# A change to a kernel

A Trainium2 kernel in raw Bass. Each change is traced through the code before it is run; then its result is given, and at the end why.

## The inputs

The reference program's inputs, by name, type and shape:

~~~text
x: float32 [3125, 256]
src: int32 [50000]
dst: int32 [50000]
edge_weight: float32 [50000]
L0_gnn_W_static: float32 [3, 64, 64]
L0_gnn_b_static: float32 [3, 64]
L0_gnn_W1: float32 [256, 128]
L0_gnn_b1: float32 [128]
L0_gnn_W2: float32 [128, 64]
L0_gnn_b2: float32 [64]
L0_gnn_W_aggr: float32 [256, 256]
L0_gnn_b_aggr: float32 [256]
L0_ffn_gate_w: float32 [256, 8]
L0_ffn_gate_b: float32 [8]
L0_ffn_w1: float32 [8, 256, 1024]
L0_ffn_b1: float32 [8, 1024]
L0_ffn_w2: float32 [8, 1024, 256]
L0_ffn_b2: float32 [8, 256]
L1_gnn_W1: float32 [256, 256]
L1_gnn_b1: float32 [256]
L1_gnn_W2: float32 [256, 256]
L1_gnn_b2: float32 [256]
L1_gnn_gamma: float32 [256]
L1_gnn_beta: float32 [256]
L1_ffn_gamma: float32 [256]
L1_ffn_beta: float32 [256]
L1_ffn_Wr: float32 [256, 8]
L1_ffn_br: float32 [8]
L1_ffn_W1: float32 [8, 256, 512]
L1_ffn_b1: float32 [8, 512]
L1_ffn_W2: float32 [8, 512, 256]
L1_ffn_b2: float32 [8, 256]
~~~

## The kernel

This version passes the check below. Parts that the changes do not touch are left out, as marked.

~~~python
from contextlib import ExitStack, contextmanager
import concourse.bass as bass
from concourse import mybir
F32 = mybir.dt.float32
BF16 = mybir.dt.bfloat16
F16 = mybir.dt.float16
I32 = mybir.dt.int32
U32 = mybir.dt.uint32
ALU = mybir.AluOpType
ACT = mybir.ActivationFunctionType
AX = mybir.AxisListType
N, D, E = 3125, 256, 50000
P = 125
T = N // P
NB = T * T
EC = E // P
C0 = 64
# ... lines 18 to 23 left out
        self.engine, self.semaphore, self.count = engine, semaphore, 0
# ... lines 25 to 29 left out
def unique(name):
    _uses[name] = _uses.get(name, 0) + 1
    return f"{name}_{_uses[name]}"
# ... lines 33 to 35 left out
    def sem(name):
        sems.append(nc.alloc_semaphore(name=unique(name)))
        return sems[-1]
# ... lines 39 to 44 left out
J = 18
# ... lines 46 to 55 left out
def move(engine, out, in_, done):
    for lo, hi in PARTS:
        engine.dma_start(out[lo:hi], in_[lo:hi]).then_inc(done, 16)
def sort_edges(nc, g):
    ROWS, B = E // P, 4
    Q = ROWS // B
    S2, C = T + 1, P + 1
    JT = J * T
    SIX = 6
    SRC, DST, W0, SRC_TILE, DST_TILE = 0, 1, 2, 5, 6
    with stage(nc) as (ctx, sem):
        sb = lambda n, s, d: ctx.enter_context(nc.sbuf_tensor(unique(n), s, d))
        bank = [ctx.enter_context(nc.psum_tensor(unique(f"bank_a{k}"), [128, 512], F32)) for k in range(8)]
        ids_i, w = sb("ids_i", [Q, 2, B * P], I32), sb("w_a", [Q, B * P], F32)
        ids, part = sb("ids", [Q, 2, B * P], F32), sb("part_a", [Q, 2, B * P], F32)
# ... lines 71 to 75 left out
        first, wanted = sb("first", [Q, T], F32), sb("wanted_a", [Q, J, T], F32)
# ... lines 77 to 84 left out
        counts, placed, total = sb("counts_a", [P, J, T], F32), sb("placed_a", [P, 1], F32), sb("total_a", [1, 2], F32)
        x, stats, small = g.x_in, sb("stats0", [P, T, 6], F32), sb("small0", [P, 4, T], F32)
        rest = sb("left0", [P, T, C0], F32)
        HID, BOTH, CHUNK = 128, D + C0, 5
# ... lines 89 to 91 left out
        skip, both = sb("skip_a", [P, 2 * CHUNK, D], F32), sb("both_a", [P, 2, T, C0], F32)
        dst_in, src_in, w_in, x_in = sem("dst_in"), sem("src_in"), sem("w_in_a"), sem("x_in_a")
# ... lines 94 to 98 left out
        bucket_read, hot_ready, based = sem("bucket_read"), sem("hot_ready_a"), sem("based")
# ... lines 100 to 400 left out
def rank_edges(nc, g):
# ... lines 402 to 405 left out
    with stage(nc) as (ctx, sem):
# ... lines 407 to 412 left out
        ones_nb, before, rest = (scratch([P, P], BF16) for _ in range(3))
# ... lines 414 to 416 left out
        count = [ctx.enter_context(nc.psum_tensor(unique(f"count{b}"), [P, 2, 512], F32)) for b in range(2)]
# ... lines 418 to 422 left out
        with nc.Block() as block:
# ... lines 424 to 444 left out
            def _(act):
                act.wait_ge(edges_in, 48)
                nc.scalar.copy(rec[:, :, 0], tmp).then_inc(w_placed, 1)
# ... lines 448 to 478 left out
                def keep(i, h, first):
                    dve.wait_ge(rank_read, i * G + W * h + W)
                    V.tensor_copy(ranks[:, bass.ds(i * G + W * h, W)], rank[:, W * h:W * h + W]).then_inc(ranks_kept, 1)
                    dve.wait_ge(ranks_kept, i * (G // W) + h + 1)
# ... lines 483 to 505 left out
            def _(pe):
                pe.wait_ge(consts, 3)
                def add(b, what, slot, start=False, inc=None):
                    for c in range(2):
                        mm = nc.tensor.matmul(count[b][:, c, 0:HB], what, hot[:, slot, c, :], start=start,
                                              stop=True, skip_group_check=True)
                    if inc is not None:
                        mm.then_inc(inc, 1)
# ... lines 514 to 527 left out
                nc.tensor.transpose(p_row[0:1, 0:P], most, g.ident[0:P, 0:P]).then_inc(row_done, 1)
def clear_graph(nc, g):
    with stage(nc) as (ctx, sem):
        zero = ctx.enter_context(nc.sbuf_tensor(unique("zero_h"), [P, NB], F32))
        zero16 = zero[:].bitcast(BF16)
        zeroed, stored = sem("zeroed_h"), sem("stored_h")
        with nc.Block() as block:
            @block.vector
# ... lines 536 to 541 stand in the diff
            def _(sp):
                sp.wait_ge(zeroed, 1)
                for t in range(T):
                    for c in range(N // NB):
                        at = slice(t * P, (t + 1) * P), slice(c * NB, (c + 1) * NB)
                        sp.dma_start(g.weights[at[0], at[1]], zero[:]).then_inc(stored, 16)
                        sp.dma_start(g.high[at[0], at[1]], zero16[:, 0:NB]).then_inc(stored, 16)
                sp.wait_ge(stored, 2 * 16 * T * (N // NB))
# ... lines 550 to 555 stand in the diff
    nc.scalar.activation(out, value, ACT.Sqrt).then_inc(done, 1)
def inverse_root(nc, dve, step, value, rooted, tmp, done):
# ... lines 558 to 563 left out
def layer_norm(nc, dve, step, x, xn, stats, small, rows_done, var_ready, rstd_ready, scale=None, shift=None,
               halfway=None):
    V = nc.vector
    one = lambda a, t: a[:, bass.ds(t, 1), :].rearrange("p a k -> p (a k)")
    FEW = 5
    with dve.Fori(0, T // FEW) as m:
        for u in range(FEW):
            V.bn_stats(one(stats, m * FEW + u), one(x, m * FEW + u)).then_inc(rows_done, 1)
# ... lines 572 to 579 left out
    V.scalar_tensor_tensor(out=var, in0=var, scalar=1.0 / D, in1=dif, op0=ALU.mult, op1=ALU.add).then_inc(var_ready, 1)
# ... lines 581 to 606 left out
        sb = lambda n, s, d: ctx.enter_context(nc.sbuf_tensor(unique(n), s, d))
        raw = sb("raw_slots", [P, CH, P, 2], F32)
        turned = [ctx.enter_context(nc.psum_tensor(unique(f"turned{k}"), [P, 2, 512], F32)) for k in range(2)]
# ... lines 610 to 612 left out
        whole = g.h[:].rearrange("p t c -> p (t c)")[:, 0:NB]
# ... lines 614 to 616 left out
            def _(sp):
                sp.dma_start(raw[:].rearrange("q c e k -> q c (e k)"),
                             g.slots.rearrange("(c q e) k -> q c (e k)", c=CH, q=P)).then_inc(slots_in, 16)
            @block.tensor
            def _(pe):
                pe.wait_ge(slots_in, 16)
                for k in range(2):
                    for c in range(CH):
                        out = turned[k][:, c // 4, (c % 4) * P:(c % 4 + 1) * P]
                        nc.tensor.transpose(out, raw[:, c, :, k], g.ident[0:P, 0:P]).then_inc(turned_done, 1)
# ... lines 627 to 638 left out
def build_blocks(nc, g):
    R = 2
    C = P + 1
    with stage(nc) as (ctx, sem):
        sb = lambda n, s, d: ctx.enter_context(nc.sbuf_tensor(unique(n), s, d))
        ps = lambda n, s: ctx.enter_context(nc.psum_tensor(unique(n), s, F32))
        hot = sb("hot_b", [P, R, 5 * 4 * C], BF16)
        degs = sb("degs_now", [P, R, 4, 4], BF16)
        turned = sb("countT", [P, R, 4, C], BF16)
        zero = sb("zero_deg", [P, T * 4], BF16)
# ... lines 649 to 666 left out
        with nc.Block() as block:
            @block.vector
            def _(dve):
# ... lines 670 to 688 left out
                def read_dyn(s, count):
                    dve.wait_ge(spread, count * NG)
# ... lines 691 to 693 left out
                def row(s, v, i, first):
                    for j in range(NG):
                        make(s, v, j, first and j < R)
                        if j == 1 and not first:
                            read_dyn(s - 1, s)
                rows(dve, row)
                read_dyn(T - 1, T)
                dve.wait_ge(blocks, T * NG)
                V.tensor_copy(g.deg[:].rearrange("p t k -> p (t k)"), p_deg[:P, 0:T * 4])
            @block.gpsimd
            def _(pool):
                def row(s, v, i, first):
                    for j in range(NG):
                        n, r, k = s * NG + j, (v * NG + j) % R, GROUPS[j]
                        if not (first and j < R):
                            pool.wait_ge(blocks, n - R + 1)
                        nc.gpsimd.tensor_copy(degs[:, r, 0:k, :], marks(s, j)[:, 4 * k:12 * k].rearrange(
                            "p (f u z) -> p u f z", f=4, z=2)[:, :, :, 0]).then_inc(degs_ready, 1)
                rows(pool, row)
# ... lines 713 to 726 stand in the diff
                    nc.scalar.copy(strip[:, r, 0:k, :], p_cw[r][:, 0:k, C:C + P]).then_inc(ev_w, 1)
                rows(act, lambda s, v, i, first: [evacuate(s, v, i, j, first and j < R) for j in range(NG)])
            @block.sync
            def _(sp):
                def row(s, v, i, first):
                    for j in range(NG):
                        n, r, k, lo = s * NG + j, (v * NG + j) % R, GROUPS[j], BASES[j] * P
                        sp.wait_ge(ev_w, n + 1)
                        for p0, p1 in PARTS:
                            sp.dma_start(g.weights[bass.ds(s * P + p0, p1 - p0), lo:lo + k * P],
                                         strip[p0:p1, r, 0:k, :].rearrange("p u e -> p (u e)")).then_inc(strip_out[r], 16)
                rows(sp, row)
                for r in range(R):
                    sp.wait_ge(strip_out[r], (T * NG + 1 - r) // R * 32)
            @block.tensor
            def _(pe):
# ... lines 743 to 745 left out
                def products(s, v, j, fresh):
                    n, r, k = s * NG + j, (v * NG + j) % R, GROUPS[j]
                    now = hot[:, r, 0:5 * k * C].rearrange("p (f u e) -> p f u e", f=5, u=k)
# ... lines 749 to 781 left out
                def row(s, v, i, first):
                    for j in range(NG):
                        n = s * NG + j
                        products(s, v, j, first and j < R)
                        if j == 0 and not first:
                            spread_group(1 - v, NG - 1, n - 1, None)
                        elif j > 0:
                            spread_group(v, j - 1, n - 1, s if j == 1 and not first else None)
# ... lines 790 to 792 left out
QUADS = [(t, min(4, T - t)) for t in range(0, T, 4)]
def turn_tiles(nc, pe, rows, width, psum, ident, wait_free, turned, rows_done=None, before=0,
               then=None):
    n = 0
    for t0, k in QUADS:
        if rows_done is not None:
            pe.wait_ge(rows_done, before + t0 + k)
        for lo in range(0, width, 128):
# ... lines 801 to 812 left out
def static_messages(nc, g):
    CHUNK = 5
    with stage(nc) as (ctx, sem):
        sb = lambda n, s, d: ctx.enter_context(nc.sbuf_tensor(unique(n), s, d))
# ... lines 817 to 821 left out
        NM = T // CHUNK
        at = lambda m: slice(m * CHUNK, (m + 1) * CHUNK)
        order = [(m, n - 2 * m) for n in range(2 * NM + 1) for m in range(NM) if 0 <= n - 2 * m < 3]
        lefts = [k for k in order if k[1] > 0]
        with nc.Block() as block:
            @block.sync
            def _(sp):
                move(sp, scaled, g.both[:, 0], product_in)
                sp.dma_start(g.b_static[:], g.L0_gnn_b_static[None, :, :].to_broadcast([P, 3, C0])).then_inc(rest_in, 16)
                sp.dma_start(g.w_static[:], g.L0_gnn_W_static.rearrange("k i o -> i k o")).then_inc(rest_in, 16)
                sp.dma_start(g.b2[:], g.L0_gnn_b2[None, :].to_broadcast([P, C0])).then_inc(rest_in, 16)
                move(sp, g.h, g.both[:, 1], rest_in)
                sp.wait_ge(rest_in, 80)
            @block.scalar
            def _(act):
                root(nc, act, g.dinv_s[:], rooted[:], deg_ready, root_done)
                def part(m, k):
                    if k == 0:
                        act.wait_ge(scaled_ready, m + 1)
                    else:
                        act.wait_ge(left_ready, lefts.index((m, k)) + 1)
                    nc.scalar.copy(g.parts[0][:, at(m), k, :], scaled[:, at(m), :]).then_inc(part_ready, 1)
# ... lines 844 to 846 left out
            def _(dve):
# ... lines 848 to 852 left out
                def start(m):
                    whole, own, dinv = scaled[:, at(m), :], g.own[:, at(m), :], g.dinv_s[:, at(m), None].to_broadcast(shape)
                    V.tensor_tensor(whole, whole, dinv, ALU.mult).then_inc(scaled_ready, 1)
                    dve.wait_ge(scaled_ready, m + 1)
                    V.tensor_tensor(own, whole, dinv, ALU.mult).then_inc(own_done, 1)
                def subtract(m, k):
                    dve.wait_ge(part_ready, order.index((m, k - 1)) + 1)
# ... lines 860 to 868 left out
                dve.wait_ge(own_done, NM)
                V.tensor_tensor(g.own[:], g.own[:], g.b_static[:, 0:1, :].to_broadcast([P, T, C0]),
                                ALU.add).then_inc(own_done, 1)
                dve.wait_ge(own_done, NM + 1)
def clear_rows(nc, pool, zero, out, cleared, done):
    nc.gpsimd.memset(zero[:], 0.0).then_inc(cleared, 1)
    pool.wait_ge(cleared, 1)
    rows = out.rearrange("(p n d) -> p n d", p=P, d=zero.shape[1])
    n = rows.shape[1]
    for lo in range(0, n, 10):
# ... lines 879 to 886 stand in the diff
        ps = lambda n: [ctx.enter_context(nc.psum_tensor(unique(f"{n}{b}"), [128, 512], F32)) for b in range(2)]
        summed, h_now = sb("summed", [P, 2, 2, C0], F32), sb("h_now", [P, 2, C0], F32)
        hT, scaled, left = sb("hT_s", [C0, 2, P], F32), sb("scaled_s", [P, 2, C0], F32), sb("left_s", [P, C0], F32)
        p_agg, p_turn, p_mul = ps("p_agg"), ps("p_turn_s"), ps("p_mul_s")
# ... lines 891 to 902 stand in the diff
        with nc.Block() as block:
            @block.gpsimd
            def _(pool):
                if i == 0:
                    nc.gpsimd.tensor_tensor(g.h[:], g.h[:], g.b2[:, None, :].to_broadcast([P, T, C0]), ALU.add).then_inc(cleared, 1)
# ... lines 908 to 914 stand in the diff
                def aggregate(d, b):
# ... lines 916 to 922 stand in the diff
                def multiply(n, b):
                    pe.wait_ge(turn_read, n + 1)
                    if again(n):
                        pe.wait_ge(scaled_ready, n - 1)
                    nc.tensor.matmul(p_mul[b][0:P, 0:C0], hT[:, b, :], g.w_static[:, i + 1, :], start=True,
                                     stop=True).then_inc(multiplied, 1)
                def turn(n, b):
                    pe.wait_ge(h_ready, n + 1)
                    if again(n):
                        pe.wait_ge(turn_read, n - 1)
                    nc.tensor.transpose(p_turn[b][0:C0, 0:P], h_now[:, b, :], g.ident[0:P, 0:P]).then_inc(h_turned, 1)
# ... lines 934 to 942 stand in the diff
            def _(act):
                def scale(n, b):
                    act.wait_ge(multiplied, n + 1)
                    if again(n):
                        act.wait_ge(split_step, (n - 1) * SPLIT)
                    nc.scalar.activation(scaled[:, b, :], p_mul[b][0:P, 0:C0], ACT.Copy,
                                         scale=g.dinv_s[:, bass.ds(n, 1)]).then_inc(scaled_ready, 1)
                def take_turned(n, b):
                    act.wait_ge(h_turned, n + 1)
                    if again(n):
                        act.wait_ge(multiplied, n - 1)
                    nc.scalar.copy(hT[:, b, :], p_turn[b][0:C0, 0:P]).then_inc(turn_read, 1)
                def body(d, b):
                    if within(d - 2):
# ... lines 957 to 964 stand in the diff
                def update(d, b):
                    dve.wait_ge(aggregated, d + 1)
                    V.tensor_reduce(summed[:, b, 0, :], p_agg[b][0:P, 0:3 * C0].rearrange("p (k c) -> p c k", k=3), AX.X,
                                    ALU.add).then_inc(agg_read, 1)
                    dve.wait_ge(agg_read, d + 1)
                    V.scalar_tensor_tensor(out=summed[:, b, 1, :], in0=summed[:, b, 0, :],
# ... lines 971 to 983 stand in the diff
                        c[0] += 1
# ... lines 985 to 987 left out
                    split3(nc, step, whole, lambda k: after[:, n, k, :], left[:])
                    V.scalar_tensor_tensor(out=g.own[:, n, :], in0=whole, scalar=g.dinv_s[:, n:n + 1],
                                           in1=g.b_static[:, i + 1, :], op0=ALU.mult, op1=ALU.add).then_inc(split_step, 1)
# ... lines 991 to 1058 stand in the diff
        rec, keyp, rank = sb("rec_x", [P, EC, 2], F32), sb("keyp_x", [P, EC], F32), sb("rank_x", [P, EC], F32)
        low, at = sb("low_x", [P, EC], F32), sb("at_x", [P, EC], U32)
# ... lines 1061 to 1066 left out
            def _(sp):
                sp.dma_start(rec[:].rearrange("p t k -> p (t k)"), g.edge_rec).then_inc(edges_in, 16)
                sp.dma_start(keyp[:], g.edge_key).then_inc(edges_in, 16)
                sp.dma_start(rank[:], g.edge_rank).then_inc(edges_in, 16)
                sp.wait_ge(blanked, 2)
                sp.dma_start(g.slots.rearrange("(p n) k -> p (n k)", p=P),
                             blank[:].rearrange("p n k -> p (n k)")).then_inc(blank_out, 16)
# ... lines 1074 to 1108 left out
def add_blocks(nc, g):
    with stage(nc) as (ctx, sem):
        sb = lambda n, s, d: ctx.enter_context(nc.sbuf_tensor(unique(n), s, d))
        ps = lambda n: ctx.enter_context(nc.psum_tensor(unique(n), [P, 512], F32))
        src16, dst16, turned = sb("src16_x", [P, P], BF16), sb("dst16_x", [P, P], BF16), sb("turned_x", [P, P], BF16)
# ... lines 1114 to 1118 left out
        p_w, p_c, p_t, p_deg, p_dyn = ps("p_w_x"), ps("p_c_x"), ps("p_t_x"), ps("p_deg_x"), ps("p_dyn_x")
        read, held, hot, product = sem("read_x"), sem("held_x"), sem("hot_x"), sem("product_x")
        turned_ready, dyn_done, updated, stored, chain = (
            sem(k) for k in ("turned_ready_x", "dyn_done_x", "updated_x", "stored_x", "chain_x"))
# ... lines 1123 to 1134 stand in the diff
                    sp.wait_ge(updated, n + 1)
                    sp.sem_inc(held)
                    sp.dma_start(g.weights[at[0], at[1]], weight[:]).then_inc(stored, 16)
                    sp.dma_start(g.high[at[0], at[1]], high[:]).then_inc(stored, 16)
                    sp.wait_ge(stored, (n + 1) * 32)
                    sp.sem_inc(held)
                buckets(sp, body)
            @block.vector
# ... lines 1143 to 1149 stand in the diff
                        ins.then_inc(chain, 1)
                        dve.wait_ge(chain, n * CHAIN + c[0])
                    b = s * T + d
                    V.tensor_copy(lane[:, 0:2], g.slot_ids[:, :, bass.ds(b, 1)].rearrange("p a c -> p (a c)"))
                    V.tensor_copy(xrow[:], g.xparts[:, bass.ds(d, 1), :, :].rearrange("p a k c -> p (a k c)"))
# ... lines 1155 to 1162 left out
                    dve.wait_ge(product, n + 1)
# ... lines 1164 to 1170 stand in the diff
                                                op1=ALU.add))
                    step(V.tensor_tensor(high[:], high[:], carry[:], ALU.add))
                    degree = flat(g.deg[:, bass.ds(d, 1), :])
                    step(V.tensor_tensor(degree, degree, p_deg[:, 0:4], ALU.add))
                    dve.wait_ge(dyn_done, n + 1)
                    step(V.tensor_reduce(v[:, 0:C0], p_dyn[:, 0:3 * C0].rearrange("p (k c) -> p c k", k=3), AX.X, ALU.add))
                    row = flat(g.dyn[:, bass.ds(s, 1), :])
                    step(V.tensor_tensor(row, row, v[:, 0:C0], ALU.add))
                    assert c[0] == CHAIN
                    dve.sem_inc(updated)
# ... lines 1181 to 1187 stand in the diff
                    nc.tensor.matmul(p_t[:, 0:P], dst16[:], src16[:], start=True, stop=True)
                    nc.tensor.matmul(p_deg[:, 0:4], dst16[:], degs[:], start=True, stop=True).then_inc(product, 1)
                    pe.wait_ge(turned_ready, n + 1)
                    nc.tensor.matmul(p_dyn[:, 0:3 * C0], turned[:], xrow[:], start=True, stop=True).then_inc(dyn_done, 1)
                buckets(pe, body)
# ... lines 1193 to 1204 left out
def add_high_counts(nc, g, i):
    rounds = nc.values_load(g.rounds[0:1, 0:1], min_val=1, max_val=2)
    with nc.If(rounds > 1):
        nc.all_engine_barrier()
        with stage(nc) as (ctx, sem):
            high = ctx.enter_context(nc.sbuf_tensor(unique("high_y"), [P, P], BF16))
            part = ctx.enter_context(nc.sbuf_tensor(unique("part_y"), [P, 3 * C0], BF16))
            v = ctx.enter_context(nc.sbuf_tensor(unique("v_y"), [P, C0], F32))
            total = ctx.enter_context(nc.psum_tensor(unique("total_y"), [P, 512], F32))
            read, taken, summed, used, chain, held = sem("read_y"), sem("taken_y"), sem("summed_y"), sem("used_y"), sem("chain_y"), sem("held_y")
# ... lines 1215 to 1218 left out
            with nc.Block() as block:
                @block.sync
                def _(sp):
                    def body(s, d, n):
                        sp.dma_start(high[:], g.high[bass.ds(s * P, P), bass.ds(d * P, P)]).then_inc(read, 16)
                        sp.wait_ge(used, n + 1)
                        sp.sem_inc(held)
                    blocks(sp, body)
                @block.tensor
                def _(pe):
                    def body(s, d, n):
                        pe.wait_ge(read, (n + 1) * 16)
                        pe.wait_ge(taken, n + 1)
                        nc.tensor.matmul(total[:, 0:3 * C0], high[:], part[:], start=True, stop=True).then_inc(summed, 1)
                    blocks(pe, body)
# ... lines 1234 to 1257 left out
def route_first(nc, g, ahead_in):
    with stage(nc) as (ctx, sem):
        sb = lambda n, s, d: ctx.enter_context(nc.sbuf_tensor(unique(n), s, d))
        ps = lambda n: ctx.enter_context(nc.psum_tensor(unique(n), [128, 512], F32))
        xn, xT = sb("xn_r", [P, T, D], F32), sb("xT_r", [128, F, N], F32)
        C, PARTS_OF = P + 1, 5
# ... lines 1264 to 1268 left out
        part, rest = sb("part_r", [P, T], F32), sb("rest_r", [P, T], F32)
# ... lines 1270 to 1277 left out
        psum = [ps(f"p_r{k}") for k in range(4)]
# ... lines 1279 to 1282 left out
        turned, turn_read, gated = sem("turned_r"), sem("turn_read_r"), sem("gated_r")
# ... lines 1284 to 1424 left out
        sb = lambda n, s, d: ctx.enter_context(nc.sbuf_tensor(unique(n), s, d))
        ps = lambda n: ctx.enter_context(nc.psum_tensor(unique(n), [128, 512], F32))
# ... lines 1427 to 1434 left out
        p_turn = [ps(f"p_turn_f{k}") for k in range(2)]
        p_hid = [ps(f"p_hid_f{k}") for k in range(3)]
        p_out = [ps(f"p_out_f{k}") for k in range(2)]
        rows_in = [sem(f"rows_in_f{k}") for k in range(2)]
        w_in, y_out = [sem(f"w_in_f{k}") for k in range(2)], [sem(f"y_out_f{k}") for k in range(2)]
        turned, turn_read = sem("turned_f"), sem("turn_read_f")
        b1_turned, b1_ready = sem("b1_turned_f"), sem("b1_ready_f")
        hid_done, hid_ready = sem("hid_done_f"), sem("hid_ready_f")
        out_done, out_read = sem("out_done_f"), sem("out_read_f")
# ... lines 1444 to 1446 left out
            def _(sp):
                for e in range(2, NE):
                    k = e % 2
                    sp.wait_ge(hid_done, (e - 1) * M1)
                    sp.dma_start(w1[:, k], g.L0_ffn_w1[e].rearrange("(f i) o -> i f o", i=128)).then_inc(w_in[k], 16)
                    sp.wait_ge(out_done, (e - 1) * CT)
                    sp.dma_start(w2[:, k], g.L0_ffn_w2[e].rearrange("(m i) o -> i m o", i=128)).then_inc(w_in[k], 16)
# ... lines 1454 to 1574 left out
PAIRS = [(t, min(2, T - t)) for t in range(0, T, 2)]
def second_gnn(nc, g):
    RING = 5
    FEW = 5
    BATCHES = [(0, 5), (5, T)]
    CHUNKS = [(t, min(4, T - t)) for t in range(0, T, 4)]
# ... lines 1581 to 1584 left out
        sb = lambda n, s, d: ctx.enter_context(nc.sbuf_tensor(unique(n), s, d))
        xn, later = sb("xn_w", [P, T, D], F32), sb("later_w", [P, T, D], F32)
        room = sb("room_w", [128, T * D], F32)
# ... lines 1588 to 1590 left out
        hT = sb("hT_w", [128, 2, F, 4 * P], F32)
# ... lines 1592 to 1612 left out
        scaled, h_ready, downed, later_ready = sem("scaled_w"), sem("h_ready_w"), sem("downed"), sem("later_ready")
        out_dve, out_act, out_ready = sem("out_dve"), sem("out_act"), sem("out_ready_w")
        bn_ready, bn_rooted, norm_ready = sem("bn_ready"), sem("bn_rooted"), sem("norm_ready")
        final_ready, back, summed, added = sem("final_ready"), sem("back"), sem("summed_w"), sem("added_w")
        nth = lambda o, s: o * T + s
        turn = lambda n: 32 * (n // RING + 1)
        within = lambda chunks, s: chunks[0][0] <= s < chunks[-1][0] + chunks[-1][1]
        pairs_of = lambda c: [(t, min(2, T - t)) for t in range(CHUNKS[c][0], CHUNKS[c][0] + CHUNKS[c][1], 2)]
        at = lambda c: slice((CHUNKS[c][0] % 16) * P, (CHUNKS[c][0] % 16 + CHUNKS[c][1]) * P)
        whole = lambda c: slice(CHUNKS[c][0] * P, (CHUNKS[c][0] + CHUNKS[c][1]) * P)
# ... lines 1623 to 1637 left out
            def _(pool):
                for o, (i, chunks) in enumerate(ORDER):
                    for s in range(T):
                        if within(chunks, s):
                            n = nth(o, s)
                            own = strips[:, n % RING, (s - chunks[0][0]) * P:(s - chunks[0][0] + 1) * P]
                            pool.wait_ge(strip_in[n % RING], turn(n))
                            nc.gpsimd.tensor_tensor(own, own, g.ident[0:P, 0:P], ALU.add).then_inc(looped, 1)
# ... lines 1646 to 1888 left out
def route_second(nc, g, w_all_in):
    with stage(nc) as (ctx, sem):
        sb = lambda n, s, d: ctx.enter_context(nc.sbuf_tensor(unique(n), s, d))
        ps = lambda n: ctx.enter_context(nc.psum_tensor(unique(n), [128, 512], F32))
        xn, xT = sb("xn_z", [P, T, D], F32), sb("xT_z", [128, F, N], F32)
        C = P + 1
# ... lines 1895 to 1901 left out
        part, rest = sb("part_z", [P, 2, T], F32), sb("rest_z", [P, 2, T], F32)
# ... lines 1903 to 1912 left out
        tiles, ends, starts = (sb(f"{k}_z", [P, NE], F32) for k in ("tiles", "ends", "starts"))
# ... lines 1914 to 1917 left out
        dve_step, turned, turn_read = sem("dve_step_z"), sem("turned_z"), sem("turn_read_z")
# ... lines 1919 to 2070 left out
        sb = lambda n, s, d: ctx.enter_context(nc.sbuf_tensor(unique(n), s, d))
        ps = lambda n: [ctx.enter_context(nc.psum_tensor(unique(f"{n}{k}"), [128, 512], F32)) for k in range(2)]
# ... lines 2073 to 2080 left out
        x_turned, x_ready, up_done, h_ready = sem("x_turned_v"), sem("x_ready_v"), sem("up_done_v"), sem("h_ready_v")
# ... lines 2082 to 2085 left out
            def _(sp):
                sp.dma_start(b1_rows[:], g.L1_ffn_b1.rearrange("e (m i) -> (e m) i", i=128)).then_inc(b1_in, 16)
# ... lines 2088 to 2211 left out
    FEW = 5
# ... lines 2213 to 2215 left out
        first_added, summed, x_out = sem("first_added"), sem("summed_u"), sem("x_out_u")
# ... lines 2217 to 2219 left out
            def _(sp):
                for m in range(T // FEW):
                    now = slice(m * FEW, (m + 1) * FEW)
                    for k in range(2):
                        move(sp, y[:, k, now, :], by_tile(g.results2[k * N:(k + 1) * N, :])[:, now, :], loaded[m])
# ... lines 2225 to 2235 left out
            def _(act):
                for m in range(T // FEW):
                    now = slice(m * FEW, (m + 1) * FEW)
                    act.wait_ge(summed, (m + 1) * FEW)
                    move(act, by_tile(g.out)[:, now, :], g.xr[:, now, :], x_out)
                act.wait_ge(x_out, T // FEW * 32)
def second_ffn(nc, g):
    with ExitStack() as ctx:
        sb = lambda n, s, d: ctx.enter_context(nc.sbuf_tensor(unique(n), s, d))
# ... lines 2245 to 2252 left out
            def _(pe):
                pe.wait_ge(w_all_in, NE * 32)
# ... lines 2255 to 2263 left out
            def _(pool):
                pool.iota(g.iota[:], pattern=[[1, 128]], base=1, channel_multiplier=0,
                          allow_small_or_imprecise_dtypes=True).then_inc(ready, 1)
                pool.memset(g.ones[:], 1.0).then_inc(ones_ready, 1)
                pool.wait_ge(ones_ready, 1)
                pool.affine_select(out=g.ident[:], in_=g.ones[:], compare_op=ALU.is_equal, fill=0.0, base=0,
                                   pattern=[[-1, 128]], channel_multiplier=1).then_inc(ready, 1)
                pool.wait_ge(ready, 2)
def program(nc, g):
# ... lines 2273 to 2277 left out
    g.skip, g.both = dram("skip_dram", (P, T, D)), dram("both_dram", (P, 2, T, C0))
    g.results = dram("results_dram", (N, D))
    g.results2 = dram("results2_dram", (2 * N, D))
    with ExitStack() as whole:
        keep = lambda ctx, n, s, d: ctx.enter_context(nc.sbuf_tensor(unique(n), s, d))
        g.spare = keep(whole, "spare", [128, 4], F32)
        g.ident, g.ones = keep(whole, "ident", [128, 128], F32), keep(whole, "ones", [128, 128], F32)
# ... lines 2285 to 2289 left out
        g.dyn, g.h = keep(whole, "dyn", [P, T, C0], F32), keep(whole, "h", [P, T, C0], F32)
        with ExitStack() as graph:
            g.xparts = keep(graph, "xparts", [P, T, 3, C0], BF16)
            with ExitStack() as build:
                g.marks = keep(build, "marks", [P, NB * FOLD], BF16)
                scratch = Scratch(g.marks)
                g.slot_ids, g.slot_deg = scratch([P, 2, NB], F32), scratch([P, NB, 4], BF16)
# ... lines 2297 to 2315 stand in the diff
            g.w1_first, g.w2_first = keep(slots, "w1_first", [128, 2, F, F1], F32), keep(slots, "w2_first", [128, 2, F1 // 128, D], F32)
            g.b2_first, g.b1_rows1 = keep(slots, "b2_first", [P, NE, D], F32), keep(slots, "b1_rows1", [NE * F1 // 128, 128], F32)
            ahead_in = nc.alloc_semaphore(name=unique("ahead_in"))
# ... lines 2319 to 2346 left out
~~~

## The check

Each version is built for the chip and then run in the instruction-level simulator with its race detector on. The run must end, and the outputs must be finite and agree with the reference within bounds. A version can fail by a data race, a semaphore race, a deadlock, NaN or inf, wrong values, a read of memory that it has not written, or a refusal by the build. The simulator fills memory that was never written with NaN and refuses most reads of bytes that still belong to an earlier tile.

## Change 1, to the kernel above

~~~diff
--- before.py
+++ after.py
@@ -536,6 +536,7 @@
             def _(dve):
                 nc.vector.memset(zero[:], 0.0).then_inc(zeroed, 1)
                 nc.vector.memset(g.room[:], 0.0)
+                nc.vector.memset(g.xr[:], 0.0)
                 nc.vector.memset(g.deg[:], 0.0)
                 nc.vector.memset(g.dyn[:], 0.0)
             @block.sync
@@ -550,6 +551,7 @@
 GROUPS = [4, 4, 4, 4, 3, 3, 3]
 BASES = [sum(GROUPS[:j]) for j in range(len(GROUPS))]
 NG = len(GROUPS)
+FIRST = GROUPS[0]
 EPS = 1e-5
 def root(nc, act, value, out, ready, done):
     act.wait_ge(ready, 1)
@@ -713,14 +715,15 @@
             @block.scalar
             def _(act):
                 def evacuate(s, v, i, j, fresh):
-                    n, r, k, lo = s * NG + j, (v * NG + j) % R, GROUPS[j], BASES[j] * P
+                    n, r, k = s * NG + j, (v * NG + j) % R, GROUPS[j]
                     act.wait_ge(counted, n + 1)
                     if not fresh:
                         act.wait_ge(spread, n - R + 1)
                     nc.scalar.copy(turned[:, r, 0:k, :].rearrange("p u e -> p (u e)"),
                                    p_t[r][:P, 0:k * C]).then_inc(ev_t, 1)
                     act.wait_ge(blocks, n + 1)
-                    nc.scalar.copy(g.counts[:, bass.ds(s, 1), lo:lo + k * P].rearrange("p a (u e) -> p (a u) e", e=P),
+                    counts, at = (g.counts, BASES[j] - FIRST) if j else (g.first_counts, 0)
+                    nc.scalar.copy(counts[:, at:at + k, bass.ds(s, 1), :].rearrange("p u a e -> p u (a e)"),
                                    p_cw[r][:, 0:k, 0:P]).then_inc(ev_c, 1)
                     if not fresh:
                         act.wait_ge(strip_out[r], (i * NG + (v * NG + j) // R) * 32)
@@ -879,8 +882,9 @@
         hi = min(lo + 10, n)
         pool.dma_start(rows[:, lo:hi, :], zero[:, None, :].to_broadcast([P, hi - lo, zero.shape[1]])).then_inc(done, 16)
     pool.wait_ge(done, -(-n // 10) * 16)
+def counts_of(g, d):
+    return g.first_counts[:, d] if d < FIRST else g.counts[:, d - FIRST]
 def static_sums(nc, g, i):
-    go_on = i < 2
     now, after = g.parts[i % 2], g.parts[(i + 1) % 2]
     with stage(nc) as (ctx, sem):
         sb = lambda n, s, d: ctx.enter_context(nc.sbuf_tensor(unique(n), s, d))
@@ -891,12 +895,12 @@
         aggregated, agg_read, before_relu, h_ready = sem("aggregated"), sem("agg_read"), sem("before_relu"), sem("h_ready")
         h_turned, turn_read, multiplied = sem("h_turned_s"), sem("turn_read_s"), sem("multiplied_s")
         scaled_ready, split_step = sem("scaled_ready"), sem("split_step")
-        zero = sb("zero_s", [P, 5 * D], F32) if i == 2 else None
+        zero = sb("zero_s", [P, 5 * D], F32) if i == 1 else None
         cleared, clear_out = sem("cleared_s"), sem("clear_out_s")
         SPLIT = 6
         row = lambda a, t: a[:, bass.ds(t, 1), :].rearrange("p a c -> p (a c)")
         def over_tiles(body):
-            for d in range(T + 3 if go_on else T):
+            for d in range(T + 3):
                 body(d, d % 2)
         within = lambda n: 0 <= n < T
         again = lambda n: n >= 2
@@ -908,7 +912,7 @@
                     pool.wait_ge(cleared, 1)
                     nc.gpsimd.tensor_tensor(g.dyn[:], g.dyn[:], g.h[:], ALU.mult).then_inc(cleared, 1)
                     pool.wait_ge(cleared, 2)
-                if i == 2:
+                if i == 1:
                     clear_rows(nc, pool, zero, g.results.rearrange("n d -> (n d)"), cleared, clear_out)
             @block.tensor
             def _(pe):
@@ -916,7 +920,7 @@
                     if again(d):
                         pe.wait_ge(agg_read, d - 1)
                     for s in range(T):
-                        mm = nc.tensor.matmul(p_agg[b][0:P, 0:3 * C0], g.counts[:, s, d * P:(d + 1) * P],
+                        mm = nc.tensor.matmul(p_agg[b][0:P, 0:3 * C0], counts_of(g, d)[:, s, :],
                                               now[:, s, :, :].rearrange("p k c -> p (k c)"),
                                               start=(s == 0), stop=(s == T - 1))
                     mm.then_inc(aggregated, 1)
@@ -934,9 +938,9 @@
                 def body(d, b):
                     if within(d):
                         aggregate(d, b)
-                    if go_on and within(d - 2):
+                    if within(d - 2):
                         multiply(d - 2, b)
-                    if go_on and within(d - 1):
+                    if within(d - 1):
                         turn(d - 1, 1 - b)
                 over_tiles(body)
             @block.scalar
@@ -957,8 +961,7 @@
                         scale(d - 2, b)
                     if within(d - 1):
                         take_turned(d - 1, 1 - b)
-                if go_on:
-                    over_tiles(body)
+                over_tiles(body)
             @block.vector
             def _(dve):
                 V = nc.vector
@@ -971,13 +974,9 @@
                                            scalar=g.dinv_s[:, bass.ds(d, 1)], in1=row(g.own, d), op0=ALU.mult,
                                            op1=ALU.add).then_inc(before_relu, 1)
                     dve.wait_ge(before_relu, d + 1)
-                    if go_on and again(d):
+                    if again(d):
                         dve.wait_ge(h_turned, d - 1)
-                    if go_on:
-                        V.tensor_scalar_max(h_now[:, b, :], summed[:, b, 1, :], 0.0).then_inc(h_ready, 1)
-                    else:
-                        V.scalar_tensor_tensor(out=row(g.h, d), in0=summed[:, b, 1, :], scalar=0.0, in1=row(g.dyn, d),
-                                               op0=ALU.max, op1=ALU.add).then_inc(h_ready, 1)
+                    V.tensor_scalar_max(h_now[:, b, :], summed[:, b, 1, :], 0.0).then_inc(h_ready, 1)
                 def split(n, b):
                     whole, c = scaled[:, b, :], [0]
                     def step(ins):
@@ -991,68 +990,123 @@
                 def body(d, b):
                     if within(d):
                         update(d, b)
-                    if go_on and within(d - 3):
+                    if within(d - 3):
                         split(d - 3, 1 - b)
                 over_tiles(body)
                 dve.wait_ge(h_ready, T)
-def first_gnn_out(nc, g):
+def last_sums(nc, g):
+    RING, FROM = 4, 16
+    now = g.parts[0]
+    xr, skip = g.xr, g.room[:, 0:2 * T * D].bitcast(F32).rearrange("p (t c) -> p t c", t=T)
     with stage(nc) as (ctx, sem):
         sb = lambda n, s, d: ctx.enter_context(nc.sbuf_tensor(unique(n), s, d))
-        skip, hT = sb("skip_g", [P, T, D], F32), sb("hT_g", [C0, N], F32)
-        x, wa, ba = g.xr, sb("wa_g", [C0, D], F32), sb("ba_g", [P, D], F32)
-        psum = [ctx.enter_context(nc.psum_tensor(unique(f"p_g{b}"), [128, 512], F32)) for b in range(8)]
-        CHUNK = 5
-        skip_in, x_in = [sem(f"skip_in{m}") for m in range(T // CHUNK)], [sem(f"x_in_g{m}") for m in range(T // CHUNK)]
-        wa_in, ba_in, turned, turn_read = sem("wa_in_g"), sem("ba_in_g"), sem("turned_g"), sem("turn_read_g")
-        skipped, based, out_done, out_read = sem("skipped_g"), sem("based_g"), sem("out_done_g"), sem("out_read_g")
-        PAIRS = [(t, min(2, T - t)) for t in range(0, T, 2)]
-        at = lambda m: slice(m * CHUNK, (m + 1) * CHUNK)
+        ps = lambda n, k: [ctx.enter_context(nc.psum_tensor(unique(f"{n}{b}"), [128, 512], F32)) for b in range(k)]
+        summed, hT = sb("summed_l", [P, 2, 2, C0], F32), sb("hT_l", [C0, 2, P], F32)
+        wa, ba = sb("wa_l", [C0, D], F32), sb("ba_l", [P, D], F32)
+        p_agg, p_turn, p_out = ps("p_agg_l", 2), ps("p_turn_l", 2), ps("p_out_l", RING)
+        aggregated, agg_read, before_relu, h_ready = sem("aggregated_l"), sem("agg_read_l"), sem("before_relu_l"), sem("h_ready_l")
+        turned, turn_read, out_done, out_read = sem("turned_l"), sem("turn_read_l"), sem("out_done_l"), sem("out_read_l")
+        FEW = 5
+        NM = T // FEW
+        x_in, skip_in = [sem(f"x_in_l{m}") for m in range(NM)], [sem(f"skip_in_l{m}") for m in range(NM)]
+        wa_in, ba_in, skipped, based = sem("wa_in_l"), sem("ba_in_l"), sem("skipped_l"), sem("based_l")
+        row = lambda a, t: a[:, t, :]
+        part = lambda c: slice(FEW * c, FEW * (c + 1))
+        begun = lambda k: 0 if k < FROM else min(3 * (k - FROM + 1), k - 1)
+        tiles = lambda k: range(begun(k - 1), begun(k))
         with nc.Block() as block:
             @block.sync
             def _(sp):
                 sp.dma_start(wa[:], g.L0_gnn_W_aggr[0:C0, :]).then_inc(wa_in, 16)
-                for m in range(T // CHUNK):
-                    move(sp, skip[:, at(m), :], g.skip[:, at(m), :], skip_in[m])
+                sp.dma_start(ba[:], g.L0_gnn_b_aggr[None, :].to_broadcast([P, D])).then_inc(ba_in, 16)
+                sp.wait_ge(aggregated, FIRST)
+                for c in range(NM):
+                    move(sp, xr[:, part(c), :], g.x.rearrange("(t p) d -> p t d", p=P)[:, part(c), :], x_in[c])
+                sp.wait_ge(aggregated, FIRST + 5)
+                for c in range(NM):
+                    move(sp, skip[:, part(c), :], g.skip[:, part(c), :], skip_in[c])
+            @block.gpsimd
+            def _(pool):
+                pool.wait_ge(ba_in, 16)
+                for c in range(NM):
+                    pool.wait_ge(skip_in[c], 32)
+                    nc.gpsimd.tensor_tensor(skip[:, part(c), :], skip[:, part(c), :],
+                                            ba[:, None, :].to_broadcast([P, FEW, D]), ALU.add).then_inc(skipped, 1)
             @block.tensor
             def _(pe):
-                turn_tiles(nc, pe, g.h, C0, psum[0:2], g.ident, turn_read, turned)
-                pe.wait_ge(wa_in, 16)
-                for n, (t0, k) in enumerate(PAIRS):
-                    pe.wait_ge(turn_read, t0 // 4 + 1)
-                    if n >= 6:
-                        pe.wait_ge(out_read, n - 5)
-                    for u in range(k):
-                        mm = nc.tensor.matmul(psum[2 + n % 6][0:P, u * D:(u + 1) * D], hT[:, (t0 + u) * P:(t0 + u + 1) * P],
-                                              wa[:], start=True, stop=True)
-                    mm.then_inc(out_done, 1)
+                def turn(q):
+                    pe.wait_ge(h_ready, q + 1)
+                    if q >= 2:
+                        pe.wait_ge(turn_read, q - 1)
+                    nc.tensor.transpose(p_turn[q % 2][0:C0, 0:P], row(g.h, q), g.ident[0:P, 0:P]).then_inc(turned, 1)
+                def multiply(q):
+                    pe.wait_ge(turn_read, q + 1)
+                    if q >= RING:
+                        pe.wait_ge(out_read, q - RING + 1)
+                    nc.tensor.matmul(p_out[q % RING][0:P, 0:D], hT[:, q % 2, :], wa[:], start=True,
+                                     stop=True).then_inc(out_done, 1)
+                def turn_and_multiply(first, last):
+                    for q in range(first, last):
+                        turn(q)
+                        if q > first:
+                            multiply(q - 1)
+                    multiply(last - 1)
+                for k in range(T):
+                    if k >= 2:
+                        pe.wait_ge(agg_read, k - 1)
+                    for s in range(T):
+                        mm = nc.tensor.matmul(p_agg[k % 2][0:P, 0:3 * C0], counts_of(g, k)[:, s, :],
+                                              now[:, s, :, :].rearrange("p k c -> p (k c)"),
+                                              start=(s == 0), stop=(s == T - 1))
+                    mm.then_inc(aggregated, 1)
+                    if k == 0:
+                        pe.wait_ge(wa_in, 16)
+                    if begun(k) > begun(k - 1):
+                        turn_and_multiply(begun(k - 1), begun(k))
+                turn_and_multiply(begun(T - 1), T)
             @block.scalar
             def _(act):
-                act.dma_start(ba[:], g.L0_gnn_b_aggr[None, :].to_broadcast([P, D])).then_inc(ba_in, 16)
-                for m in range(T // CHUNK):
-                    move(act, x[:, at(m), :], g.x.rearrange("(t p) d -> p t d", p=P)[:, at(m), :], x_in[m])
-                for q, (t0, k) in enumerate(QUADS):
+                for q in range(T):
                     act.wait_ge(turned, q + 1)
-                    nc.scalar.copy(hT[:, t0 * P:(t0 + k) * P], psum[q % 2][0:C0, 0:k * P]).then_inc(turn_read, 1)
+                    if q >= 2:
+                        act.wait_ge(out_done, q - 1)
+                    nc.scalar.copy(hT[:, q % 2, :], p_turn[q % 2][0:C0, 0:P]).then_inc(turn_read, 1)
             @block.vector
             def _(dve):
                 V = nc.vector
-                dve.wait_ge(ba_in, 16)
-                n = 0
-                for m in range(T // CHUNK):
-                    dve.wait_ge(skip_in[m], 32)
-                    V.tensor_tensor(skip[:, at(m), :], skip[:, at(m), :], ba[:, None, :].to_broadcast([P, CHUNK, D]),
-                                    ALU.add).then_inc(skipped, 1)
-                    dve.wait_ge(x_in[m], 32)
-                    dve.wait_ge(skipped, m + 1)
-                    V.tensor_tensor(x[:, at(m), :], x[:, at(m), :], skip[:, at(m), :], ALU.add).then_inc(based, 1)
-                    dve.wait_ge(based, m + 1)
-                    while n < len(PAIRS) and sum(PAIRS[n]) <= (m + 1) * CHUNK:
-                        t0, k = PAIRS[n]
-                        dve.wait_ge(out_done, n + 1)
-                        V.tensor_tensor(x[:, t0:t0 + k, :],
-                                        psum[2 + n % 6][0:P, 0:k * D].rearrange("p (u c) -> p u c", u=k),
-                                        x[:, t0:t0 + k, :], ALU.add).then_inc(out_read, 1)
-                        n += 1
+                def update(k, b):
+                    dve.wait_ge(aggregated, k + 1)
+                    V.tensor_reduce(summed[:, b, 0, :], p_agg[b][0:P, 0:3 * C0].rearrange("p (k c) -> p c k", k=3), AX.X,
+                                    ALU.add).then_inc(agg_read, 1)
+                    dve.wait_ge(agg_read, k + 1)
+                    V.scalar_tensor_tensor(out=summed[:, b, 1, :], in0=summed[:, b, 0, :], scalar=g.dinv_s[:, k:k + 1],
+                                           in1=row(g.own, k), op0=ALU.mult, op1=ALU.add).then_inc(before_relu, 1)
+                    dve.wait_ge(before_relu, k + 1)
+                    V.scalar_tensor_tensor(out=row(g.h, k), in0=summed[:, b, 1, :], scalar=0.0, in1=row(g.dyn, k),
+                                           op0=ALU.max, op1=ALU.add).then_inc(h_ready, 1)
+                def base(c):
+                    dve.wait_ge(x_in[c], 32)
+                    dve.wait_ge(skipped, c + 1)
+                    V.tensor_tensor(xr[:, part(c), :], xr[:, part(c), :], skip[:, part(c), :], ALU.add).then_inc(based, 1)
+                def add(q):
+                    dve.wait_ge(based, q // FEW + 1)
+                    dve.wait_ge(out_done, q + 1)
+                    V.tensor_tensor(xr[:, q, :], xr[:, q, :], p_out[q % RING][0:P, 0:D],
+                                    ALU.add).then_inc(out_read, 1)
+                bases = 0
+                for k in range(T):
+                    update(k, k % 2)
+                    for q in tiles(k):
+                        while bases * FEW <= q:
+                            base(bases)
+                            bases += 1
+                        add(q)
+                while bases < NM:
+                    base(bases)
+                    bases += 1
+                for q in range(begun(T - 1), T):
+                    add(q)
+                dve.wait_ge(out_read, T)
 def scatter_again(nc, g):
     with stage(nc) as (ctx, sem):
         sb = lambda n, s, d: ctx.enter_context(nc.sbuf_tensor(unique(n), s, d))
@@ -1123,12 +1177,14 @@
         CHAIN = 9
         def buckets(engine, body):
             with engine.Fori(0, T) as s:
-                with engine.Fori(0, T) as d:
-                    body(s, d, s * T + d)
+                with engine.Fori(0, FIRST) as d:
+                    body(s, d, s * T + d, g.first_counts, 0)
+                with engine.Fori(FIRST, T) as d:
+                    body(s, d, s * T + d, g.counts, FIRST)
         with nc.Block() as block:
             @block.sync
             def _(sp):
-                def body(s, d, n):
+                def body(s, d, n, counts, begin):
                     at = bass.ds(s * P, P), bass.ds(d * P, P)
                     sp.dma_start(weight[:], g.weights[at[0], at[1]]).then_inc(read, 16)
                     sp.dma_start(high[:], g.high[at[0], at[1]]).then_inc(read, 16)
@@ -1143,7 +1199,7 @@
             def _(dve):
                 V = nc.vector
                 flat = lambda a: a.rearrange("p a c -> p (a c)")
-                def body(s, d, n):
+                def body(s, d, n, counts, begin):
                     c = [0]
                     def step(ins):
                         c[0] += 1
@@ -1164,7 +1220,7 @@
                     V.tensor_copy(turned[:], p_t[:, 0:P]).then_inc(turned_ready, 1)
                     dve.wait_ge(read, (n + 1) * 32)
                     step(V.tensor_tensor(weight[:], weight[:], p_w[:, 0:P], ALU.add))
-                    count = flat(g.counts[:, bass.ds(s, 1), bass.ds(d * P, P)])
+                    count = counts[:, bass.ds(d - begin, 1), bass.ds(s, 1), :].rearrange("p a b e -> p (a b e)")
                     step(V.tensor_tensor(v[:], count, p_c[:, 0:P], ALU.add))
                     step(V.tensor_scalar(carry[:], v[:], 256.0, None, ALU.is_ge))
                     step(V.scalar_tensor_tensor(out=count, in0=carry[:], scalar=-256.0, in1=v[:], op0=ALU.mult,
@@ -1181,7 +1237,7 @@
                 buckets(dve, body)
             @block.tensor
             def _(pe):
-                def body(s, d, n):
+                def body(s, d, n, counts, begin):
                     pe.wait_ge(hot, n + 1)
                     nc.tensor.matmul(p_w[:, 0:P], src32[:], dst32[:], start=True, stop=True)
                     nc.tensor.matmul(p_c[:, 0:P], src16[:], dst16[:], start=True, stop=True)
@@ -2297,19 +2353,22 @@
                 with ExitStack() as ctx:
                     g.x_in = keep(ctx, "x_in", [P, T, D], F32)
                     sort_edges(nc, g)
-                g.room = graph.enter_context(nc.sbuf_tensor(unique("counts"), [P, T * N + 3], BF16, side="right"))
-                g.counts = g.room[:, 0:T * N].rearrange("p (t n) -> p t n", n=N)
+                g.xr = whole.enter_context(nc.sbuf_tensor(unique("xr"), [P, T, D], F32, side="right"))
+                g.room = graph.enter_context(nc.sbuf_tensor(unique("counts"), [P, (T - FIRST) * N + 3], BF16, side="right"))
+                g.first_counts = g.xr[:].rearrange("p t c -> p (t c)").bitcast(BF16)[:, 0:FIRST * N].rearrange(
+                    "p (d s e) -> p d s e", d=FIRST, s=T)
+                g.counts = g.room[:, 0:(T - FIRST) * N].rearrange("p (d s e) -> p d s e", d=T - FIRST, s=T)
                 build_blocks(nc, g)
                 further_rounds(nc, g)
             g.parts, g.own = (g.xparts, keep(graph, "parts", [P, T, 3, C0], BF16)), keep(graph, "own", [P, T, C0], F32)
             g.w_static, g.b_static = keep(graph, "w_static", [C0, 3, C0], F32), keep(graph, "b_static", [P, 3, C0], F32)
             g.dinv_s, g.b2 = keep(graph, "dinv_s", [P, T], F32), keep(graph, "b2", [P, C0], F32)
             static_messages(nc, g)
-            for i in range(3):
+            for i in range(2):
                 add_high_counts(nc, g, i)
                 static_sums(nc, g, i)
-        g.xr = keep(whole, "xr", [P, T, D], F32)
-        first_gnn_out(nc, g)
+            add_high_counts(nc, g, 2)
+            last_sums(nc, g)
         with ExitStack() as slots:
             g.row_at1, g.out_at1 = keep(slots, "row_at1", [P, SLOTS], U32), keep(slots, "out_at1", [P, SLOTS], U32)
             g.share_at1 = keep(slots, "share_at1", [P, SLOTS], F32)
~~~

### Trace

**Step 1. Hunks in order.**
- `clear_graph` adds a memset of `g.xr`. `FIRST = 4` is new.
- `evacuate` writes counts as [p, d, s, e], group 0 into `g.first_counts` and the rest into `g.counts`.
- `static_sums` now runs for i = 0, 1. `go_on` is removed, `clear_rows` moves to i == 1, and the matmul reads `counts_of(g, d)`.
- `last_sums` replaces the third `static_sums` and `first_gnn_out`. It uses 8 banks, ring 4, `xr` over the first counts and `skip` over `g.room`.
- `add_blocks` splits its inner loop into 0..4 and 4..25.
- The program allocates `xr` on the right, then a smaller `room`.

**Step 2. Views and sizes.** `xr` is 25·256·4 = 25600 bytes, or 12800 bf16 elements. `first_counts` takes 4·3125 = 12500, so it fits. `room` is 21·3125+3 = 65628 bf16. That is even, so its F32 view keeps whole rows (131256 bytes, a multiple of 4). `skip` takes 12800 bf16 = 6400 F32 = 25·256. The bitcasts are legal in size and alignment.

**Step 3. Are all counts written?** j=0 gives `(g.first_counts, 0)` with k=4, so d 0..3. j=1 gives at = 4−4 = 0, d 4..7. j=6 gives at = 22−4 = 18, k=3, so slots 18..20 of 21. `lo` has no use in the rest of `evacuate`. The output [P, k, P] matches `p_cw[r][:, 0:k, 0:P]`. Over s = 0..24 every byte that `counts_of` reads is written. The pads are never read as counts, and `skip` and `xr` are filled by DMA before they are read.

**Step 4. Further rounds.** `g.room`, and now `g.xr`, are cleared. In `buckets`, d = 0..3 reaches `first_counts` at d−0 and d = 4..24 reaches `counts` at d−4. n = s·25+d still runs 0..624 in order, so the waits `n + 1`, `(n + 1) * 32` and `n * CHAIN + c[0]` keep their values. The three printed bodies take five arguments. Whether another body or another user of `g.counts` sits in the left-out lines is not shown.

**Step 5. `static_sums` without `go_on`.** For i < 2 `go_on` was always true, so its removal changes nothing there. At i = 1, `cleared` in `clear_rows` is the first increment in that stage, and `wait_ge(cleared, 1)` is met by the memset alone. i = 1 reads `parts[1]` and writes `parts[0]`. `last_sums` reads `g.parts[0]`, and `own` carries `b_static[:, 2]`. These are the right operands for the third layer.

**Step 6. Does the DMA into `xr` overtake matmul reads?** SP waits `aggregated` ≥ 4. Increment k comes on the last matmul of d = k−1, so d 0..3 are finished; the Trainium skill's tensor-engine page says matmuls complete in program order. `first_counts` has no later reader. `skip` covers 12800/3125 = 4.096 tiles, so slots 0..4, d 4..8. SP waits `FIRST + 5` = 9, and d = 8 is finished at 9. The fifth tile, only partly covered, is inside that wait.

**Step 7. The tile schedule.** `begun(k)` is 0 up to k=15, then 3, 6, 9, 12, 15, 18, 21, 22, 23 for k = 16..24. The last call handles q = 23, 24. Every q is turned once. `tiles(k)` on the vector engine gives the same ranges.

**Step 8. First trips on PE, k = 16.** It waits `agg_read` ≥ 15, aggregates, then runs turn 0, turn 1, multiply 0, turn 2 (`turn_read` ≥ 1), multiply 1, multiply 2. `h_ready` ≥ 3 was met long before. ACT for q=2 waits `out_done` ≥ 1, and multiply 0 precedes turn 2, so no cycle arises. DVE does update(16) after `aggregated` 17, then base(0), add 0..2.

**Step 9. Middle trip, k = 17.** PE needs `agg_read` ≥ 16, which is update(15). multiply(4) needs `out_read` ≥ 1 and multiply(5) needs 2; adds 0 and 1 follow update(16), which needs only aggregate 16. At k = 18, multiply(8) needs `out_read` ≥ 5, and adds 0..5 come by DVE's k = 17. In general, of PE's work the adds of trip k wait only for trip k, whose aggregation is already issued.

**Step 10. Last trips.** At k = 23, q = 21 needs `h_ready` ≥ 22. At k = 24, q = 22 needs `h_ready` ≥ 23, given by update(22), before DVE's adds at k=22. After the loop, turn(24) needs `h_ready` 25: DVE does add(21), update(24), add(22), all supplied. multiply(24) needs `out_read` 21, met by add(20). DVE then adds 23 and 24 and waits for 25. The schedule ends.

**Step 11. Can buffers be overwritten early?** `p_agg[b]` waits `agg_read` ≥ k−1, so tile k−2 is read. `p_turn` waits `turn_read` ≥ q−1. `hT` waits `out_done` ≥ q−1, the multiply of q−2. `p_out[q % 4]` waits `out_read` ≥ q−3, the add of q−4. In `summed`, slot 1 of k is written two updates after its reader on the same engine, with `agg_read` and `before_relu` waits between; the PSUM page calls VectorE strict FIFO. Banks total 2+2+4 = 8, each used by one role.

**Step 12. `xr`, `skip`, `ba`.** Pool waits `ba_in` 16 and `skip_in[c]` 32, then increments `skipped`. DVE waits `x_in[c]` 32 and `skipped` ≥ c+1. add(q) waits `based` ≥ q//5+1; q=5 triggers base(1) first. `move` gives 32 per part, the value the removed code used. Each chunk has its own semaphore, so no other DMA can fill its count. Pool touches SBUF only. `wa_in` is waited at k = 0, ahead of any multiply.

**Step 13. Space.** Old room: 78128·2 = 156256. New `xr` + `room`: 25600+131256 = 156856, so +600 bytes in every graph stage. In `build_blocks` the visible buffers are `hot` 10080, `degs` 64, `turned` 2016 and `zero` 200. Base parts are `xparts` 9600, `dyn` and `h` 12800, constants about 1950, and `marks` 1250·FOLD. FOLD is left out; `12*k` suggests 12, hence 15000. The sum is near 208.6 thousand against about 212992 bytes. Buffer lines 649 to 666 and the builder's real limit are not printed, so the total cannot be closed. It remains a risk. `last_sums` adds only 4096 bytes, less than `static_sums` with `zero` (about 8400), which previously fit beside the same buffers.

**Step 14. Weighing.** No ordering, value or deadlock fault follows from the printed lines. The riskiest new access is the DMA of `skip` over counts d 4..8, closed by `sp.wait_ge(aggregated, FIRST + 5)`. The remaining doubt is the 600-byte growth where space is tight, together with unseen users of the old layout. The forecast is a pass.

Verdict before the run: it passes the check (chance of passing: 79 in 100).

### Result

The version passed the check. It also gave the right result on a Trainium2 chip.

## Why change 1 passed

A near version read memory that it had not written, or went out of bounds:

~~~text
RuntimeError: Attempt to read data for sbuf tensor xr_1 (id: 124) accessed memory that's potentially conflicting with
  - counts_1 (line 2353, 
~~~

From that version to this one (the hunks that bear on the fault; 14 others are left out):

~~~diff
--- before.py
+++ after.py
@@ -993,8 +998,5 @@
     RING, FROM = 4, 16
     now = g.parts[0]
-    order = list(range(T - 1, -1, -1))
-    xr = g.room[:, T * N + 3 - 2 * T * D:T * N + 3].bitcast(F32).rearrange("p (t c) -> p t c", t=T)
-    SKIP_AT = 15 * N + 3
-    skip = g.room[:, SKIP_AT:SKIP_AT + 2 * T * D].bitcast(F32).rearrange("p (t c) -> p t c", t=T)
+    xr, skip = g.xr, g.room[:, 0:2 * T * D].bitcast(F32).rearrange("p (t c) -> p t c", t=T)
     with stage(nc) as (ctx, sem):
         sb = lambda n, s, d: ctx.enter_context(nc.sbuf_tensor(unique(n), s, d))
@@ -1018,8 +1020,8 @@
                 sp.dma_start(wa[:], g.L0_gnn_W_aggr[0:C0, :]).then_inc(wa_in, 16)
                 sp.dma_start(ba[:], g.L0_gnn_b_aggr[None, :].to_broadcast([P, D])).then_inc(ba_in, 16)
-                sp.wait_ge(aggregated, 5)
+                sp.wait_ge(aggregated, FIRST)
                 for c in range(NM):
                     move(sp, xr[:, part(c), :], g.x.rearrange("(t p) d -> p t d", p=P)[:, part(c), :], x_in[c])
-                sp.wait_ge(aggregated, 10)
+                sp.wait_ge(aggregated, FIRST + 5)
                 for c in range(NM):
                     move(sp, skip[:, part(c), :], g.skip[:, part(c), :], skip_in[c])
@@ -2351,6 +2354,9 @@
                     g.x_in = keep(ctx, "x_in", [P, T, D], F32)
                     sort_edges(nc, g)
-                g.room = graph.enter_context(nc.sbuf_tensor(unique("counts"), [P, T * N + 3], BF16, side="right"))
-                g.counts = g.room[:, 3:T * N + 3].rearrange("p (d s e) -> p d s e", d=T, s=T)
+                g.xr = whole.enter_context(nc.sbuf_tensor(unique("xr"), [P, T, D], F32, side="right"))
+                g.room = graph.enter_context(nc.sbuf_tensor(unique("counts"), [P, (T - FIRST) * N + 3], BF16, side="right"))
+                g.first_counts = g.xr[:].rearrange("p t c -> p (t c)").bitcast(BF16)[:, 0:FIRST * N].rearrange(
+                    "p (d s e) -> p d s e", d=FIRST, s=T)
+                g.counts = g.room[:, 0:(T - FIRST) * N].rearrange("p (d s e) -> p d s e", d=T - FIRST, s=T)
                 build_blocks(nc, g)
                 further_rounds(nc, g)
@@ -2364,5 +2370,4 @@
             add_high_counts(nc, g, 2)
             last_sums(nc, g)
-        g.xr = whole.enter_context(nc.sbuf_tensor(unique("xr"), [P, T, D], F32, side="right"))
         with ExitStack() as slots:
             g.row_at1, g.out_at1 = keep(slots, "row_at1", [P, SLOTS], U32), keep(slots, "out_at1", [P, SLOTS], U32)
~~~

The easiest place to break was who owns the bytes of `g.xr`. `last_sums` writes the result there, and stages after the `graph` stack closes use it (the printed output stage reads `g.xr`). This version allocates `xr` in `whole`, before `room`, and makes `g.first_counts` a bitcast view of it. `xr, skip = g.xr, g.room[...]` then writes the result under the name later read. Reuse of those bytes inside the tensor is ordered by `sp.wait_ge(aggregated, FIRST)`: four aggregations are finished, and nothing reads `first_counts` afterwards.

The near version wrote the result through `g.room[:, T * N + 3 - 2 * T * D:T * N + 3]`, a view of `counts`. It allocated a fresh `xr` only after `graph` had closed, counting on the same bytes. Its run stopped on a read of `xr_1` that conflicts with `counts_1`. The bytes still belonged to the earlier tensor, and no printed line between that allocation and the later stages wrote them as `xr`. The message is cut and does not name the reading instruction; a later stage is likely.

The deciding rule comes from the check and its message: most reads are refused where the bytes still hold another tensor's data.

`skip` stays a view of `room`, but it is used only within `last_sums`.

The trace in hindsight. Steps 6 to 12 closed ordering, ring reuse and termination; their waits and counts recount correctly. Step 2 checked sizes of the views, but no step said that the result must be written under the name `xr` that outlives `graph`, so the ownership risk was closed only in effect.

Step 13 says "`last_sums` adds only 4096 bytes". The printed shapes give 1024 + 1000 + 1024 + 1024 = 4072, and the conclusion holds. Its `build_blocks` total rested on a guessed FOLD and left-out lines. Step 4 left unseen users of the old layout open. The pass settles both doubts: the kernel fits, and no left-out user fails the check.

To carry over. When a result is built in bytes borrowed from another SBUF tensor and must outlive it, check that it is written under the longer-lived tensor's own name. Make the short-lived data the view, not the result.
